# A change to a kernel

A Trainium2 kernel in raw Bass. Each change is traced through the code before it is run; then its result is given, and at the end why.

## The inputs

From the reference program:

~~~python
kernel_name = 'mk_cond_resid_d1_seqx_r2_3a38c0'
_drawn_inputs = setup_inputs
def setup_inputs(seed: int=0):
    np.random.seed(seed)
    _w = jnp.asarray
    def _rec_inputs():
        import jax
        import jax.numpy as jnp
        _rk = jax.random.key(seed)
        x = -0.0003929 + 0.9999 * jax.random.normal(jax.random.fold_in(_rk, 1), (8, 1024, 512), jnp.float32)
        _lenS = 1024 - jax.random.randint(jax.random.fold_in(_rk, 7), (8,), 0, max(1, 1024 // 4) + 1, jnp.int32)
        _lenS2 = 1024 - jax.random.randint(jax.random.fold_in(_rk, 8), (8,), 0, max(1, 1024 // 4) + 1, jnp.int32)
        itok_BxS_2_50255 = jax.random.randint(jax.random.fold_in(_rk, 11), (8, 1024), 2, 25128, jnp.int32)
        cond_1024 = -0.00920427 + 1.00102 * jax.random.normal(jax.random.fold_in(_rk, 12), (8, 512), jnp.float32)
        return (x, itok_BxS_2_50255, cond_1024)
    x, itok_BxS_2_50255, cond_1024 = _rec_inputs()
    def _L0_cond_setup():
        import jax, jax.numpy as jnp
        import numpy as np
        HASH_PRIME = 5099
        MIN_CAPACITY = 4
        key = jax.random.key(seed)
        ks = jax.random.split(key, 8)
        B, T, D, F, E = (8, 1024, 512, 1024, 16)
        return {'x': jax.random.normal(ks[0], (B, T, D), dtype=jnp.float32), 'token_ids': jax.random.randint(ks[1], (B, T), 0, 50257, dtype=jnp.int32), 'shift_state': jax.random.normal(ks[2], (B, D), dtype=jnp.float32), 'time_maa_k': jax.random.uniform(ks[3], (D,), dtype=jnp.float32), 'time_maa_r': jax.random.uniform(ks[4], (D,), dtype=jnp.float32), 'w_recept': jax.random.normal(ks[5], (D, D), dtype=jnp.float32) * 0.02, 'w_key': jax.random.normal(ks[6], (E, D, F), dtype=jnp.float32) * 0.02, 'w_value': jax.random.normal(ks[7], (E, F, D), dtype=jnp.float32) * 0.02}
    _L0_cond_all = _L0_cond_setup()
    _L0_cond_in = {k: v for k, v in _L0_cond_all.items() if k in ('time_maa_k', 'time_maa_r', 'w_recept', 'w_key', 'w_value')}
    del _L0_cond_all
    return {'x': x, 'itok_BxS_2_50255': itok_BxS_2_50255, 'cond_1024': cond_1024, 'L0_cond_time_maa_k': _L0_cond_in['time_maa_k'], 'L0_cond_time_maa_r': _L0_cond_in['time_maa_r'], 'L0_cond_w_recept': _L0_cond_in['w_recept'], 'L0_cond_w_key': _L0_cond_in['w_key'], 'L0_cond_w_value': _L0_cond_in['w_value']}
def setup_inputs(seed=0):
    import zlib
    import numpy as np
    out = dict(_drawn_inputs(seed))
    spreads = {}
    factors = {'cond_1024': 8.0, 'L0_cond_time_maa_r': 8.0, 'L0_cond_w_recept': 6.101}
    for name, (base, spread) in spreads.items():
        noise = np.random.default_rng([zlib.crc32(name.encode()), seed]).standard_normal(out[name].shape)
        drawn = base * np.exp(spread * noise) if base else spread * noise
        out[name] = jnp.asarray(drawn.astype(out[name].dtype))
    for name, factor in factors.items():
        out[name] = (out[name] * factor).astype(out[name].dtype)
    return out
~~~

## The kernel

This version passes the check below.

~~~python
import math
from contextlib import ExitStack
import concourse.bass as bass
from concourse import mybir
F32 = mybir.dt.float32
F32R = mybir.dt.float32r
BF16 = mybir.dt.bfloat16
I32 = mybir.dt.int32
ALU = mybir.AluOpType
ACT = mybir.ActivationFunctionType
AX_X = mybir.AxisListType.X
HASH_PRIME = 5099
P = 128
RAW_SLOTS = 3
H_SLOTS = 3
X_SLOTS = 3
BLOCK = 32
MIX_SLOTS = 5
WARM = 9
R_BANKS = 7
HALF = 256
def moe_token_shift(nc, x, pairs, xs_t, ids, maa_k, maa_r, w_recept_t, w_key, w_value, out, gates):
    B, T = ids.shape
    E, D, F = w_key.shape
    N = B * T
    C = N // E
    J = N // P
    ST = C // P
    A = N // P
    G = N // C
    Q = P // BLOCK
    DQ = D // Q
    SB = C // BLOCK
    GB = T // C
    KD, KF = D // P, F // P
    assert E & (E - 1) == 0 and E * C == N and T & (T - 1) == 0 and T % J == 0 and T % C == 0
    assert D == 512 and F == 2 * D and ST == KD == Q == 4 and KF == 8 and G == 16
    assert DQ == KD * BLOCK
    unhash = pow(HASH_PRIME, -1, E)
    CHUNK = F
    FPC = CHUNK // D
    NCH = KD + KF // FPC
    N_CONST = 6
    PE_COUNT, PE_DROP = 7, 13
    DVE_ROUTE = (1, 3, 4, 5, 7, 8, 9, 10, 12, 13, 15, 16, 19, 52)
    FIRST_XK = (56, 57, 58, 59, 60, 61, 62, 63)
    FIRST_KEY = (46, 49, 52, 55)
    FIRST_TILE = (0, 1, 1, 1, 1, 2, 3)
    LATE_TILES = 6
    with ExitStack() as ctx:
        def sb(name, shape, dt):
            return ctx.enter_context(nc.sbuf_tensor(name, shape, dt))
        def psum(name):
            return ctx.enter_context(nc.psum_tensor(name, [P, 512], F32))
        def sem(name):
            return ctx.enter_context(nc.semaphore(name))
        maar = sb("maar", [P, KD], F32)
        keep_r = sb("keep_r", [P, KD], F32)
        warm = sb("warm", [P, 512], BF16)
        maak = sb("maak", [P, KD], F32)
        sigmoid_table = sb("sigmoid_table", [P, 1], F32)
        tok_id = sb("tok_id", [P, J], I32)
        place = sb("place", [P, J], I32)
        tok_q = sb("tok_q", [P, Q * A], I32)
        lane_i = sb("lane_i", [P, 1], I32)
        quarter_i = sb("quarter_i", [P, 1], I32)
        quarter = sb("quarter", [P, 1], F32)
        mask = sb("mask", [P, A], F32)
        row_tok = sb("row_tok", [P, A], I32)
        row_pair = sb("row_pair", [P, E * SB], I32)
        raw = sb("raw", [P, RAW_SLOTS, CHUNK], F32)
        gate = sb("gate", [P, ST, D], F32)
        phase1_words = []
        with ExitStack() as phase1:
            def p1(name, shape, dt=F32):
                phase1_words.append(math.prod(shape[1:]))
                return phase1.enter_context(nc.sbuf_tensor(name, shape, dt))
            xT = p1("xT", [P, X_SLOTS, KD, 1 + C])
            wr_raw = p1("wr_raw", [P, KD, D])
            wr_hi = p1("wr_hi", [P, KD, D], F32R)
            wr_lo = p1("wr_lo", [P, KD, D], F32R)
            mix = p1("mix", [P, MIX_SLOTS, C])
            xr_hi = p1("xr_hi", [P, 2, KD, C], F32R)
            xr_lo = p1("xr_lo", [P, 2, KD, C], F32R)
        pair_odd = sb("pair_odd", [P, SB, 2 * DQ], F32)
        wv_hi = sb("wv_hi", [P, KF, D], F32R)
        wv_lo = sb("wv_lo", [P, KF, D], F32R)
        hid = sb("hid", [P, H_SLOTS, C], F32)
        h_hi = sb("h_hi", [P, KF, C], F32R)
        h_lo = sb("h_lo", [P, KF, C], F32R)
        sb("phase1_rest", [P, sum(phase1_words) - 4 * KF * C - H_SLOTS * C - SB * 2 * DQ], F32)
        with ExitStack() as routing:
            def rt(name, shape, dt=F32):
                return routing.enter_context(nc.sbuf_tensor(name, shape, dt))
            residue = rt("residue", [P, E], I32)
            residue_b = rt("residue_b", [P, E], BF16)
            segment = rt("segment", [P, E, J], BF16)
            onehot = rt("onehot", [P, E, J], BF16)
            cum = rt("cum", [P, E, J])
            prod = rt("prod", [P, E, J])
            tri = rt("tri", [P, P], BF16)
            ones = rt("ones", [P, P], BF16)
            totals = rt("totals", [P, E], BF16)
            drop_total = rt("drop_total", [P, 1], BF16)
            wide = {name: rt(name, [P, J], dt) for name, dt in (
                ("id_i", I32), ("id_low", I32), ("id_low_b", BF16), ("e_i", I32), ("e_f", F32),
                ("slot_keep", F32), ("within", F32), ("keep", F32), ("drop", F32), ("drop_cum", F32),
                ("drop_rank", F32), ("slot_drop", F32), ("slot_i", I32),
                ("b_i", I32), ("a_i", I32), ("ones_j", F32))}
            slot_base = rt("slot_base", [P, E])
            off = rt("off", [P, E])
            filled = rt("filled", [P, E])
            empty = rt("empty", [P, E])
            empty_incl = rt("empty_incl", [P, E])
            empty_excl = rt("empty_excl", [P, E])
            slot_pos = rt("slot_pos", [P, ST])
        id_i = wide["id_i"][:, :]
        wk_hi = sb("wk_hi", [P, KD, F], F32R)
        wk_lo = sb("wk_lo", [P, KD, F], F32R)
        xrow = sb("xrow", [P, ST, D], F32)
        pair_even = sb("pair_even", [P, SB, 2 * DQ], F32)
        prev_t = sb("prev_t", [P, 2, C], F32)
        cur_t = sb("cur_t", [P, 2, C], F32)
        xk_hi = sb("xk_hi", [P, KD, C], F32R)
        xk_lo = sb("xk_lo", [P, KD, C], F32R)
        pair = [pair_even, pair_odd]
        acc = [psum(f"acc{i}") for i in range(R_BANKS)]
        rt_bank = psum("rt_bank")
        def r_bank(n):
            return acc[(n + (R_BANKS - G * ST % R_BANKS)) % R_BANKS]
        count_ps = rt_bank[:, 0:2 * E]
        drop_ps = rt_bank[:, 2 * E:2 * E + 1]
        slot_tok = nc.dram_tensor("slot_tok", (N, 1), I32, kind="Internal").ap()
        s_ids = sem("s_ids")
        s_maar = sem("s_maar")
        s_warm = sem("s_warm")
        s_keep = sem("s_keep")
        s_x_half = sem("s_x_half")
        s_wr_half = sem("s_wr_half")
        s_diff = sem("s_diff")
        s_mix_half = sem("s_mix_half")
        s_maak = sem("s_maak")
        s_wrec = [sem(f"s_wrec{k}") for k in range(KD)]
        s_raw = [sem(f"s_raw{i}") for i in range(RAW_SLOTS)]
        s_x = [[sem(f"s_x{b}{k}") for k in range(KD)] for b in range(X_SLOTS)]
        s_store = [sem(f"s_store{t}") for t in range(ST)]
        s_cur = [sem(f"s_cur{t}") for t in range(ST)]
        s_pair = [sem(f"s_pair{b}") for b in range(2)]
        s_pair_first = [sem(f"s_pair_first{h}") for h in range(2)]
        s_gat = [sem(f"s_gat{t}") for t in range(ST)]
        s_scat = [sem(f"s_scat{t}") for t in range(ST)]
        s_zero = sem("s_zero")
        s_table = sem("s_table")
        s_const = sem("s_const")
        s_route = sem("s_route")
        s_totals = sem("s_totals")
        s_drops = sem("s_drops")
        s_count = sem("s_count")
        s_place = sem("s_place")
        s_row_tok = sem("s_row_tok")
        s_put = [sem(f"s_put{i}") for i in range(4)]
        s_tok = sem("s_tok")
        s_rows = sem("s_rows")
        s_wrhi = sem("s_wrhi")
        s_wrlo = sem("s_wrlo")
        s_base = sem("s_base")
        s_base_half = sem("s_base_half")
        s_mix = sem("s_mix")
        s_rhi = sem("s_rhi")
        s_rlo = sem("s_rlo")
        s_R = sem("s_R")
        s_chunk = sem("s_chunk")
        s_sig = sem("s_sig")
        s_whi = sem("s_whi")
        s_wlo = sem("s_wlo")
        s_first_block = sem("s_first_block")
        s_first_diff = sem("s_first_diff")
        s_first_xk = sem("s_first_xk")
        s_first_xhi = sem("s_first_xhi")
        s_first_xlo = sem("s_first_xlo")
        s_block = sem("s_block")
        s_xdiff = sem("s_xdiff")
        s_xk = sem("s_xk")
        s_xhi = sem("s_xhi")
        s_xlo = sem("s_xlo")
        s_U = sem("s_U")
        s_relu = sem("s_relu")
        s_sq = sem("s_sq")
        s_hhi = sem("s_hhi")
        s_hlo = sem("s_hlo")
        s_D = sem("s_D")
        s_y = sem("s_y")
        s_res = sem("s_res")
        def await_mixed(eng, n):
            if n < 2:
                eng.wait_ge(s_mix_half, 2 * n + 2)
            else:
                eng.wait_ge(s_mix, n - 1)
        def await_high(eng, n, halves=2):
            eng.wait_ge(s_rhi, 2 * n + halves if n < 2 else n + 3)
        block = ctx.enter_context(nc.Block())
        @block.sync
        def _(sp):
            def load_group(g, k):
                if g >= X_SLOTS:
                    await_mixed(sp, KD * (g - X_SLOTS) + k)
                first = g * C + g // GB
                sp.dma_start(xT[:, g % X_SLOTS, k, :],
                             xs_t[k * P:(k + 1) * P, first:first + 1 + C]).then_inc(
                                 s_x[g % X_SLOTS][k], 16)
            def store_gates(g):
                for t in range(ST):
                    sp.wait_ge(s_sig, g * ST + t + 1)
                    sp.dma_start(gates[g * C + t * P:g * C + (t + 1) * P, :],
                                 gate[:, t, :]).then_inc(s_store[t], 16)
            key = w_key.rearrange("e (k p) f -> e k p f", p=P)
            value = w_value.rearrange("e (c i p) d -> e c p i d", p=P, i=FPC)
            def load_weight(n):
                e, c = divmod(n, NCH)
                if n >= RAW_SLOTS:
                    sp.wait_ge(s_wlo, n - RAW_SLOTS + 1)
                slot = raw[:, n % RAW_SLOTS, :]
                if c < KD:
                    sp.dma_start(slot, key[e, c]).then_inc(s_raw[n % RAW_SLOTS], 16)
                else:
                    sp.dma_start(slot.rearrange("p (i d) -> p i d", i=FPC),
                                 value[e, c - KD]).then_inc(s_raw[n % RAW_SLOTS], 16)
            sp.dma_start(xT[:, 0, 0, 0:1 + HALF], xs_t[0:P, 0:1 + HALF]).then_inc(s_x_half, 16)
            sp.dma_start(xT[:, 0, 0, 1 + HALF:1 + C], xs_t[0:P, 1 + HALF:1 + C]).then_inc(s_x[0][0], 16)
            sp.dma_start(wr_raw[:, 0, HALF:D], w_recept_t[0:P, HALF:D]).then_inc(s_wrec[0], 16)
            for k in range(1, KD):
                if k >= 2:
                    sp.wait_ge(s_wrec[k - 2], 16)
                load_group(0, k)
                sp.dma_start(wr_raw[:, k, :], w_recept_t[k * P:(k + 1) * P, :]).then_inc(s_wrec[k], 16)
                if k == 1:
                    sp.dma_start(id_i, ids.rearrange("b (q j) -> (b q) j", j=J)).then_inc(s_ids, 16)
            sp.wait_ge(s_wrec[KD - 2], 16)
            for k in range(KD):
                load_group(1, k)
            sp.dma_start(maak[:, :], maa_k[:, :]).then_inc(s_maak, 16)
            for n in range(RAW_SLOTS):
                load_weight(n)
            for k in range(KD):
                load_group(2, k)
            for g in range(G):
                if g + X_SLOTS < G:
                    for k in range(KD):
                        load_group(g + X_SLOTS, k)
                for c in range(KD):
                    if FIRST_KEY[c] // KD == g:
                        load_weight(RAW_SLOTS + c)
                store_gates(g)
            for n in range(RAW_SLOTS + KD, E * NCH):
                load_weight(n)
            for t in range(ST):
                sp.wait_ge(s_scat[t], 16 * E)
        @block.gpsimd
        def _(pool):
            small_ints = {"allow_small_or_imprecise_dtypes": True}
            pool.memset(warm[:, :], 0.0).then_inc(s_warm, 1)
            pool.iota(residue[:, :], [[unhash, E]], base=0, channel_multiplier=0).then_inc(s_table, 1)
            pool.wait_ge(s_maar, 16)
            pool.tensor_scalar(keep_r[:, :], maar[:, :], -1.0, 1.0, ALU.mult, ALU.add).then_inc(s_keep, 1)
            pool.memset(segment[:, :, :], 1.0).then_inc(s_zero, 1)
            pool.wait_ge(s_zero, 1)
            pool.memset(segment[:, :, 0:1], 0.0).then_inc(s_table, 1)
            pool.memset(tri[:, :], 1.0).then_inc(s_zero, 1)
            pool.memset(ones[:, :], 1.0).then_inc(s_const, 1)
            pool.wait_ge(s_zero, 2)
            pool.affine_select(out=tri[:, :], in_=tri[:, :], compare_op=ALU.is_gt, fill=0.0,
                               base=0, pattern=[[1, P]], channel_multiplier=-1).then_inc(s_const, 1)
            pool.iota(slot_base[:, :], [[C, E]], base=-1, channel_multiplier=0,
                      **small_ints).then_inc(s_const, 1)
            pool.memset(wide["ones_j"][:, :], 1.0).then_inc(s_const, 1)
            pool.iota(lane_i[:, :], [[0, 1]], base=0, channel_multiplier=1).then_inc(s_const, 1)
            pool.iota(slot_pos[:, :], [[P, ST]], base=0, channel_multiplier=1,
                      **small_ints).then_inc(s_const, 1)
            pool.iota(tok_id[:, :], [[1, J]], base=0, channel_multiplier=J).then_inc(s_zero, 1)
            def gather(table, e, t, rows, dst, s):
                a = e * ST + t
                pool.indirect_dma_start(dst, None, table,
                                        bass.IndirectOffsetOnAxis(rows[:, a:a + 1], 0)).then_inc(s, 16)
            def gather_cur(e, t):
                if e > 0:
                    pool.wait_ge(s_scat[t], 16 * e)
                gather(x, e, t, row_tok, xrow[:, t, :], s_cur[t])
            def gather_gate(e, t):
                if e > 0:
                    pool.wait_ge(s_res, (e - 1) * ST + t + 1)
                gather(gates, e, t, row_tok, gate[:, t, :], s_gat[t])
            def gather_pairs(e):
                if e == 2:
                    pool.wait_ge(s_first_block, 4 * KD)
                elif e > 2:
                    pool.wait_ge(s_block, 2 * KD * (e - 2))
                for i in range(SB):
                    a = e * SB + i
                    pool.indirect_dma_start(pair[e % 2][:, i, :], None, pairs,
                                            bass.IndirectOffsetOnAxis(row_pair[:, a:a + 1], 0)).then_inc(
                                                s_pair[e % 2] if e > 0 else s_pair_first[2 * i // SB], 16)
            def scatter(e, t):
                a = e * ST + t
                pool.wait_ge(s_res, e * ST + t + 1)
                pool.indirect_dma_start(out, bass.IndirectOffsetOnAxis(row_tok[:, a:a + 1], 0),
                                        xrow[:, t, :], None).then_inc(s_scat[t], 16)
            pool.wait_ge(s_zero, 3)
            pool.wait_ge(s_place, 1)
            for j in range(J):
                pool.indirect_dma_start(slot_tok, bass.IndirectOffsetOnAxis(place[:, j:j + 1], 0),
                                        tok_id[:, j:j + 1], None).then_inc(s_put[j % 4], 16)
            for i in range(4):
                pool.wait_ge(s_put[i], 16 * J // 4)
            for q in range(Q):
                lanes = slice(q * BLOCK, (q + 1) * BLOCK)
                pool.dma_start(tok_q[lanes, :].rearrange("r (b a) -> r b a", b=Q),
                               slot_tok.rearrange("(b r a) o -> r b (a o)", b=Q, r=BLOCK)).then_inc(s_tok, 16)
            pool.dma_start(row_tok[:, :], slot_tok.rearrange("(p a) o -> p (a o)", p=P)).then_inc(s_row_tok, 16)
            pool.wait_ge(s_rows, 1)
            gather_pairs(0)
            pool.wait_ge(s_row_tok, 16)
            for t in range(ST):
                gather_cur(0, t)
            await_mixed(pool, G * KD - 1)
            gather_pairs(1)
            for t in range(ST):
                pool.wait_ge(s_store[t], 16 * G)
            for t in range(ST):
                gather_gate(0, t)
            for e in range(E):
                if e + 2 < E:
                    gather_pairs(e + 2)
                for t in range(ST):
                    scatter(e, t)
                    if e + 1 < E:
                        gather_gate(e + 1, t)
                        if t > 0:
                            gather_cur(e + 1, t - 1)
                if e + 1 < E:
                    gather_cur(e + 1, ST - 1)
                if e + 2 == E:
                    pool.drain()
        def weight_dst(n, key, value):
            c = n % NCH
            return key[:, c, :] if c < KD else value[:, (c - KD) * FPC:(c - KD + 1) * FPC, :].rearrange(
                "p i d -> p (i d)")
        @block.scalar
        def _(act):
            def base_xr(n):
                g, k = divmod(n, KD)
                act.wait_ge(s_x[g % X_SLOTS][k], 16 * (g // X_SLOTS + 1))
                if g == 0:
                    act.wait_ge(s_keep, 1)
                if n >= MIX_SLOTS:
                    act.wait_ge(s_rlo, n - MIX_SLOTS + 1)
                act.activation(mix[:, n % MIX_SLOTS, :], xT[:, g % X_SLOTS, k, 1:1 + C], ACT.Copy,
                               scale=keep_r[:, k:k + 1]).then_inc(s_base, 1)
            def split_xr(g, k):
                n = g * KD + k
                await_mixed(act, n)
                if g >= 2:
                    if k < KD - 1:
                        act.wait_ge(s_chunk, (KD - 1) * (g - 2) + k + 1)
                    else:
                        act.wait_ge(s_R, ST * (g - 1))
                act.copy(xr_hi[:, g % 2, k, :], mix[:, n % MIX_SLOTS, :]).then_inc(s_rhi, 1)
            def sigmoids(g, tiles):
                for t in tiles:
                    act.wait_ge(s_R, g * ST + t + 1)
                    if g > 0:
                        act.wait_ge(s_store[t], 16 * g)
                    act.activation(gate[:, t, :], r_bank(g * ST + t)[:, :], ACT.Sigmoid).then_inc(s_sig, 1)
            def split_weight(n):
                e, c = divmod(n, NCH)
                act.wait_ge(s_raw[n % RAW_SLOTS], 16 * (n // RAW_SLOTS + 1))
                if n == 0:
                    act.wait_ge(s_place, 1)
                if e > 0 and c == 0:
                    act.wait_ge(s_U, KF * e)
                if e > 0 and c == KD:
                    act.wait_ge(s_D, ST * e)
                act.copy(weight_dst(n, wk_hi, wv_hi), raw[:, n % RAW_SLOTS, :]).then_inc(s_whi, 1)
            def split_first_xk(i):
                half, k = divmod(i, KD)
                cols = slice(half * HALF, (half + 1) * HALF)
                act.wait_ge(s_first_xk, i + 1)
                act.copy(xk_hi[:, k, cols], prev_t[:, k % 2, cols]).then_inc(s_first_xhi, 1)
            def split_xk(e, k):
                act.wait_ge(s_xk, (e - 1) * KD + k + 1)
                act.wait_ge(s_U, KF * e)
                act.copy(xk_hi[:, k, :], prev_t[:, k % 2, :]).then_inc(s_xhi, 1)
            def relu(n):
                act.wait_ge(s_U, n + 1)
                if n >= H_SLOTS:
                    act.wait_ge(s_hlo, n - H_SLOTS + 1)
                act.activation(hid[:, n % H_SLOTS, :], acc[n % 4][:, :], ACT.Relu).then_inc(s_relu, 1)
            def split_hidden(n):
                act.wait_ge(s_sq, n + 1)
                act.copy(h_hi[:, n % KF, :], hid[:, n % H_SLOTS, :]).then_inc(s_hhi, 1)
            def split_w_recept(k):
                act.wait_ge(s_wrec[k], 16)
                act.copy(wr_hi[:, k, :], wr_raw[:, k, :]).then_inc(s_wrhi, 1)
            act.dma_start(maar[:, :], maa_r[:, :]).then_inc(s_maar, 16)
            act.dma_start(wr_raw[:, 0, 0:HALF], w_recept_t[0:P, 0:HALF]).then_inc(s_wr_half, 16)
            act.wait_ge(s_warm, 1)
            act.activation(sigmoid_table[:, :], warm[:, 0:1], ACT.Sigmoid)
            act.wait_ge(s_wr_half, 16)
            act.copy(wr_hi[:, 0, 0:HALF], wr_raw[:, 0, 0:HALF])
            act.wait_ge(s_wrec[0], 16)
            act.copy(wr_hi[:, 0, HALF:D], wr_raw[:, 0, HALF:D]).then_inc(s_wrhi, 1)
            halves = (slice(0, HALF), slice(HALF, C))
            for i, h in enumerate(halves):
                act.wait_ge(s_mix_half, i + 1)
                act.copy(xr_hi[:, 0, 0, h], mix[:, 0, h]).then_inc(s_rhi, 1)
            act.wait_ge(s_x[0][1], 16)
            act.wait_ge(s_keep, 1)
            for h in halves:
                act.activation(mix[:, 1, h], xT[:, 0, 1, 1 + h.start:1 + h.stop], ACT.Copy,
                               scale=keep_r[:, 1:2]).then_inc(s_base_half, 1)
            split_w_recept(1)
            for i, h in enumerate(halves):
                act.wait_ge(s_mix_half, 3 + i)
                act.copy(xr_hi[:, 0, 1, h], mix[:, 1, h]).then_inc(s_rhi, 1)
            base_xr(2)
            for k in range(2, KD):
                split_w_recept(k)
                split_xr(0, k)
                base_xr(k + 1)
            for g in range(G):
                for k in range(KD):
                    if g + 1 < G:
                        if (g + 1) * KD + k + 1 < G * KD:
                            base_xr((g + 1) * KD + k + 1)
                        split_xr(g + 1, k)
                    if g * KD + k in FIRST_KEY:
                        split_weight(FIRST_KEY.index(g * KD + k))
                    if g * KD + k in FIRST_XK:
                        split_first_xk(FIRST_XK.index(g * KD + k))
                    if k == FIRST_TILE[min(g, len(FIRST_TILE) - 1)]:
                        sigmoids(g, (0,))
                    if g < LATE_TILES and k == FIRST_TILE[g] + 1:
                        sigmoids(g, (1, 2, 3))
                    elif g > LATE_TILES and k == 0:
                        sigmoids(g - 1, (1, 2, 3))
            sigmoids(G - 1, (1, 2, 3))
            for e in range(E):
                for m in range(KF):
                    n = e * KF + m
                    relu(n)
                    if m > 0:
                        split_hidden(n - 1)
                    if m < NCH - KD:
                        split_weight(e * NCH + KD + m)
                split_hidden(n)
                if e + 1 < E:
                    w = (e + 1) * NCH
                    for k in range(KD):
                        split_weight(w + k)
                        split_xk(e + 1, k)
        @block.vector
        def _(dve):
            steps = [0]
            v = {name: t[:, :] for name, t in wide.items()}
            def step(ins, read_next=True):
                steps[0] += 1
                ins.then_inc(s_route, 1)
                if read_next:
                    dve.wait_ge(s_route, steps[0])
            def over_j(w):
                return w[:, :].unsqueeze(2).to_broadcast([P, w.shape[1], J])
            def over(w, n):
                return w.unsqueeze(1).to_broadcast([P, n, w.shape[1]])
            by_token = prod[:, :, :].rearrange("p e j -> p (e j)").rearrange("p (j e) -> p j e", e=E)
            def residues():
                dve.wait_ge(s_table, 1)
                step(dve.tensor_scalar(residue[:, :], residue[:, :], E - 1, None, ALU.bitwise_and))
                step(dve.tensor_copy(residue_b[:, :], residue[:, :]), False)
            def routing():
                dve.wait_ge(s_ids, 16)
                step(dve.tensor_scalar(v["id_low"], v["id_i"], E - 1, None, ALU.bitwise_and))
                step(dve.tensor_copy(v["id_low_b"], v["id_low"]))
                step(dve.tensor_tensor(onehot[:, :, :], over(v["id_low_b"], E), over_j(residue_b),
                                       ALU.is_equal))
                yield
                dve.wait_ge(s_table, 2)
                dve.wait_ge(s_const, N_CONST)
                step(dve.tensor_tensor_scan(cum[:, :, :].rearrange("p e j -> p (e j)"),
                                            segment[:, :, :].rearrange("p e j -> p (e j)"),
                                            onehot[:, :, :].rearrange("p e j -> p (e j)"), 0.0,
                                            ALU.mult, ALU.add))
                dve.tensor_copy(totals[:, :], cum[:, :, J - 1]).then_inc(s_totals, 1)
                yield
                step(dve.tensor_scalar(v["e_i"], v["id_low"], HASH_PRIME % E, None, ALU.mult))
                step(dve.tensor_scalar(v["e_i"], v["e_i"], E - 1, None, ALU.bitwise_and))
                step(dve.tensor_copy(v["e_f"], v["e_i"]), False)
                yield
                dve.wait_ge(s_count, 1)
                step(dve.tensor_tensor(off[:, :], count_ps[:, 0:E], slot_base[:, :], ALU.add), False)
                step(dve.tensor_scalar(filled[:, :], count_ps[:, E:2 * E], float(C), None, ALU.min))
                step(dve.tensor_tensor(cum[:, :, :], cum[:, :, :], over_j(off), ALU.add), False)
                step(dve.tensor_scalar(empty[:, :], filled[:, :], -1.0, float(C), ALU.mult, ALU.add))
                yield
                step(dve.tensor_tensor(by_token.rearrange("p j e -> p e j"), cum[:, :, :], onehot[:, :, :],
                                       ALU.mult), False)
                step(dve.tensor_tensor_scan(empty_incl[:, :], v["ones_j"][:, 0:E], empty[:, :], 0.0,
                                            ALU.mult, ALU.add))
                yield
                step(dve.tensor_reduce(v["slot_keep"], by_token, AX_X, ALU.add), False)
                step(dve.tensor_tensor(empty_excl[:, :], empty_incl[:, :], empty[:, :], ALU.subtract))
                yield
                step(dve.scalar_tensor_tensor(v["within"], v["e_f"], -float(C), v["slot_keep"],
                                              ALU.mult, ALU.add))
                step(dve.tensor_scalar(v["drop"], v["within"], float(C), None, ALU.is_ge))
                step(dve.tensor_tensor_scan(v["drop_cum"], v["ones_j"], v["drop"], 0.0, ALU.mult,
                                            ALU.add))
                dve.tensor_copy(drop_total[:, :], v["drop_cum"][:, J - 1:J]).then_inc(s_drops, 1)
                yield
                step(dve.tensor_scalar(v["keep"], v["within"], float(C), None, ALU.is_lt))
                step(dve.tensor_tensor(v["slot_keep"], v["slot_keep"], v["keep"], ALU.mult), False)
                yield
                dve.wait_ge(s_count, 2)
                step(dve.tensor_scalar(v["drop_rank"], v["drop_cum"], drop_ps[:, 0:1], -1.0,
                                       ALU.add, ALU.add))
                step(dve.tensor_tensor(by_token, v["drop_rank"].unsqueeze(2).to_broadcast([P, J, E]),
                                       over(empty_excl[:, :], J), ALU.is_ge))
                yield
                step(dve.tensor_tensor(by_token, by_token, over(filled[:, :], J), ALU.mult))
                yield
                step(dve.tensor_reduce(v["slot_drop"], by_token, AX_X, ALU.add))
                yield
                step(dve.tensor_tensor(v["slot_drop"], v["slot_drop"], v["drop_rank"], ALU.add))
                step(dve.tensor_tensor(v["slot_drop"], v["slot_drop"], v["drop"], ALU.mult))
                step(dve.tensor_tensor(v["slot_i"], v["slot_keep"], v["slot_drop"], ALU.add))
                step(dve.tensor_scalar(v["a_i"], v["slot_i"], P.bit_length() - 1, None,
                                       ALU.logical_shift_right), False)
                step(dve.tensor_scalar(v["b_i"], v["slot_i"], P - 1, None, ALU.bitwise_and))
                dve.scalar_tensor_tensor(place[:, :], v["b_i"], A, v["a_i"], ALU.mult,
                                         ALU.add).then_inc(s_place, 1)
                yield
                step(dve.tensor_tensor(mask[:, :].rearrange("p (e t) -> p e t", t=ST),
                                       slot_pos[:, :].unsqueeze(1).to_broadcast([P, E, ST]),
                                       filled[:, :].unsqueeze(2).to_broadcast([P, E, ST]), ALU.is_lt))
                step(dve.tensor_scalar(quarter_i[:, :], lane_i[:, :], BLOCK.bit_length() - 1, None,
                                       ALU.logical_shift_right))
                step(dve.tensor_copy(quarter[:, :], quarter_i[:, :]))
                yield
                dve.wait_ge(s_tok, 16 * Q)
                dve.tensor_scalar(row_pair[:, :].rearrange("p (a b) -> p b a", b=Q),
                                  tok_q[:, :].rearrange("p (b a) -> p b a", b=Q), float(Q),
                                  quarter[:, 0:1], ALU.mult, ALU.add).then_inc(s_rows, 1)
                yield
            def mix_xr(g, k):
                n = g * KD + k
                slot = mix[:, n % MIX_SLOTS, :]
                dve.wait_ge(s_base, n - 1)
                dve.scalar_tensor_tensor(slot, xT[:, g % X_SLOTS, k, 0:C], maar[:, k:k + 1], slot,
                                         ALU.mult, ALU.add).then_inc(s_mix, 1)
            def split_xr(n):
                g, k = divmod(n, KD)
                await_high(dve, n)
                dve.tensor_tensor(xr_lo[:, g % 2, k, :], mix[:, n % MIX_SLOTS, :],
                                  xr_hi[:, g % 2, k, :].bitcast(F32), ALU.subtract).then_inc(s_rlo, 1)
            def split_weight(n):
                dve.wait_ge(s_whi, n + 1)
                dve.tensor_tensor(weight_dst(n, wk_lo, wv_lo), raw[:, n % RAW_SLOTS, :],
                                  weight_dst(n, wk_hi, wv_hi).bitcast(F32), ALU.subtract).then_inc(s_wlo, 1)
            def mix_first_xk(i):
                half, c = divmod(i, KD)
                blocks, cols = slice(half * SB // 2, (half + 1) * SB // 2), slice(half * HALF, (half + 1) * HALF)
                prev, cur = prev_t[:, c % 2, cols], cur_t[:, c % 2, cols]
                if c == 0:
                    dve.wait_ge(s_pair_first[half], 16 * SB // 2)
                if c >= 2:
                    dve.wait_ge(s_first_xlo, i - 1)
                for part, dst in enumerate((prev, cur)):
                    first = part * DQ + c * BLOCK
                    dve.transpose(dst.rearrange("p (s r) -> p s r", r=BLOCK),
                                  pair[0][:, blocks, first:first + BLOCK]).then_inc(s_first_block, 1)
                dve.wait_ge(s_first_block, 2 * i + 2)
                dve.tensor_tensor(prev, prev, cur, ALU.subtract).then_inc(s_first_diff, 1)
                dve.wait_ge(s_first_diff, i + 1)
                dve.scalar_tensor_tensor(prev, prev, maak[:, c:c + 1], cur,
                                         ALU.mult, ALU.add).then_inc(s_first_xk, 1)
            def split_first_xk(i):
                half, k = divmod(i, KD)
                cols = slice(half * HALF, (half + 1) * HALF)
                dve.wait_ge(s_first_xhi, i + 1)
                dve.tensor_tensor(xk_lo[:, k, cols], prev_t[:, k % 2, cols], xk_hi[:, k, cols].bitcast(F32),
                                  ALU.subtract).then_inc(s_first_xlo, 1)
            def mix_xk(e, c):
                n = (e - 1) * KD + c
                prev, cur = prev_t[:, c % 2, :], cur_t[:, c % 2, :]
                if c == 0:
                    dve.wait_ge(s_pair[e % 2], 16 * SB * (e // 2 + e % 2))
                if n >= 2:
                    dve.wait_ge(s_xlo, n - 1)
                elif n == 0:
                    dve.wait_ge(s_first_xlo, 2 * KD)
                for half, dst in enumerate((prev, cur)):
                    first = half * DQ + c * BLOCK
                    dve.transpose(dst.rearrange("p (s r) -> p s r", r=BLOCK),
                                  pair[e % 2][:, :, first:first + BLOCK]).then_inc(s_block, 1)
                dve.wait_ge(s_block, 2 * n + 2)
                dve.tensor_tensor(prev, prev, cur, ALU.subtract).then_inc(s_xdiff, 1)
                dve.wait_ge(s_xdiff, n + 1)
                dve.scalar_tensor_tensor(prev, prev, maak[:, c:c + 1], cur,
                                         ALU.mult, ALU.add).then_inc(s_xk, 1)
            def split_xk(e, k):
                dve.wait_ge(s_xhi, (e - 1) * KD + k + 1)
                dve.tensor_tensor(xk_lo[:, k, :], prev_t[:, k % 2, :], xk_hi[:, k, :].bitcast(F32),
                                  ALU.subtract).then_inc(s_xlo, 1)
            def square(n):
                dve.wait_ge(s_relu, n + 1)
                h = hid[:, n % H_SLOTS, :]
                dve.tensor_tensor(h, h, h, ALU.mult).then_inc(s_sq, 1)
            def split_hidden(n):
                dve.wait_ge(s_hhi, n + 1)
                dve.tensor_tensor(h_lo[:, n % KF, :], hid[:, n % H_SLOTS, :],
                                  h_hi[:, n % KF, :].bitcast(F32), ALU.subtract).then_inc(s_hlo, 1)
            def result(e, t):
                n = e * ST + t
                dve.wait_ge(s_D, n + 1)
                dve.wait_ge(s_gat[t], 16 * (e + 1))
                dve.wait_ge(s_cur[t], 16 * (e + 1))
                dve.scalar_tensor_tensor(gate[:, t, :], acc[t][:, :], mask[:, n:n + 1], gate[:, t, :],
                                         ALU.mult, ALU.mult).then_inc(s_y, 1)
                dve.wait_ge(s_y, n + 1)
                dve.tensor_tensor(xrow[:, t, :], gate[:, t, :], xrow[:, t, :], ALU.add).then_inc(s_res, 1)
            def first_xr():
                halves = (slice(0, HALF), slice(HALF, C))
                here = [xT[:, 0, 0, 1 + h.start:1 + h.stop] for h in halves]
                for i, h in enumerate(halves):
                    dve.wait_ge((s_x_half, s_x[0][0])[i], 16)
                    dve.tensor_tensor(mix[:, 0, h], xT[:, 0, 0, h], here[i], ALU.subtract).then_inc(s_diff, 1)
                dve.wait_ge(s_maar, 16)
                for i, h in enumerate(halves):
                    dve.wait_ge(s_diff, i + 1)
                    dve.scalar_tensor_tensor(mix[:, 0, h], mix[:, 0, h], maar[:, 0:1], here[i],
                                             ALU.mult, ALU.add).then_inc(s_mix_half, 1)
                dve.wait_ge(s_wrhi, 1)
                dve.tensor_tensor(wr_lo[:, 0, :], wr_raw[:, 0, :], wr_hi[:, 0, :].bitcast(F32),
                                  ALU.subtract).then_inc(s_wrlo, 1)
                dve.wait_ge(s_mix_half, 2)
                await_high(dve, 0)
                dve.tensor_tensor(xr_lo[:, 0, 0, :], mix[:, 0, :], xr_hi[:, 0, 0, :].bitcast(F32),
                                  ALU.subtract).then_inc(s_rlo, 1)
            def second_xr():
                for i, h in enumerate((slice(0, HALF), slice(HALF, C))):
                    dve.wait_ge(s_base_half, i + 1)
                    dve.scalar_tensor_tensor(mix[:, 1, h], xT[:, 0, 1, h], maar[:, 1:2], mix[:, 1, h],
                                             ALU.mult, ALU.add).then_inc(s_mix_half, 1)
            route = routing()
            residues()
            first_xr()
            second_xr()
            mixed = 2
            for r in range(1 - KD, G * KD):
                n = r + KD
                while mixed < min(G * KD, n + (1 if n < KD else 2)):
                    mix_xr(*divmod(mixed, KD))
                    mixed += 1
                if r < 0:
                    dve.wait_ge(s_wrhi, n + 1)
                    dve.tensor_tensor(wr_lo[:, n, :], wr_raw[:, n, :], wr_hi[:, n, :].bitcast(F32),
                                      ALU.subtract).then_inc(s_wrlo, 1)
                if n < G * KD:
                    split_xr(n)
                if r in FIRST_KEY:
                    split_weight(FIRST_KEY.index(r))
                if r in DVE_ROUTE:
                    next(route)
                if r in FIRST_XK:
                    i = FIRST_XK.index(r)
                    if i == 0:
                        dve.wait_ge(s_maak, 16)
                    if i == KD:
                        split_first_xk(i - 1)
                    mix_first_xk(i)
                    if i > 0 and i != KD:
                        split_first_xk(i - 1)
            split_first_xk(2 * KD - 1)
            for e in range(E):
                for m in range(KF):
                    n = e * KF + m
                    square(n)
                    if m > 0:
                        split_hidden(n - 1)
                    if m < NCH - KD:
                        split_weight(e * NCH + KD + m)
                    elif m in (4, 6) and e + 1 < E:
                        mix_xk(e + 1, (m - 4) // 2)
                split_hidden(n)
                if e + 1 == E:
                    for t in range(ST):
                        result(e, t)
                    continue
                w = (e + 1) * NCH
                split_weight(w)
                split_xk(e + 1, 0)
                mix_xk(e + 1, 2)
                result(e, 0)
                split_weight(w + 1)
                split_xk(e + 1, 1)
                mix_xk(e + 1, 3)
                result(e, 1)
                split_weight(w + 2)
                split_xk(e + 1, 2)
                result(e, 2)
                split_weight(w + 3)
                split_xk(e + 1, 3)
                result(e, 3)
        @block.tensor
        def _(pe):
            def triple(bank, hi, lo, m_hi, m_lo, first, last):
                pe.matmul(bank[:, :], hi, m_hi, start=first, stop=False)
                pe.matmul(bank[:, :], hi, m_lo, start=False, stop=False)
                return pe.matmul(bank[:, :], lo, m_hi, start=False, stop=last)
            def warm_up():
                pe.wait_ge(s_warm, 1)
                for i in range(WARM):
                    pe.matmul(acc[0][:, :], warm[:, 0:P], warm[:, :], start=True, stop=True)
            def first_receptance(k):
                pe.wait_ge(s_wrhi, k + 1)
                for t in range(ST):
                    if t % 2 == 0:
                        await_high(pe, k, 1 + t // 2)
                    pe.matmul(r_bank(t)[:, :], xr_hi[:, 0, k, t * P:(t + 1) * P], wr_hi[:, k, :],
                              start=(k == 0), stop=False)
                pe.wait_ge(s_wrlo, k + 1)
                for t in range(ST):
                    pe.matmul(r_bank(t)[:, :], xr_hi[:, 0, k, t * P:(t + 1) * P], wr_lo[:, k, :],
                              start=False, stop=False)
                pe.wait_ge(s_rlo, k + 1)
                for t in range(ST):
                    mm = pe.matmul(r_bank(t)[:, :], xr_lo[:, 0, k, t * P:(t + 1) * P], wr_hi[:, k, :],
                                   start=False, stop=False)
                mm.then_inc(s_chunk, 1)
            def receptance(g, k):
                pe.wait_ge(s_rlo, g * KD + k + 1)
                if g == 0:
                    pe.wait_ge(s_wrlo, k + 1)
                for t in range(ST):
                    n = g * ST + t
                    if k == 0 and n >= R_BANKS:
                        pe.wait_ge(s_sig, n - R_BANKS + 1)
                    rows = slice(t * P, (t + 1) * P)
                    mm = triple(r_bank(n), xr_hi[:, g % 2, k, rows], xr_lo[:, g % 2, k, rows],
                                wr_hi[:, k, :], wr_lo[:, k, :], k == 0, k == KD - 1)
                    if k == KD - 1:
                        mm.then_inc(s_R, 1)
                    elif t == ST - 1:
                        mm.then_inc(s_chunk, 1)
            def count():
                pe.wait_ge(s_totals, 1)
                pe.matmul(count_ps[:, 0:E], tri[:, :], totals[:, :], start=True, stop=True)
                pe.matmul(count_ps[:, E:2 * E], ones[:, :], totals[:, :], start=True,
                          stop=True).then_inc(s_count, 1)
            def count_drops():
                pe.wait_ge(s_drops, 1)
                pe.matmul(drop_ps[:, 0:1], tri[:, :], drop_total[:, :], start=True,
                          stop=True).then_inc(s_count, 1)
            def up(e, m):
                n = e * KF + m
                if m >= 4:
                    pe.wait_ge(s_relu, n - 3)
                elif e == 0:
                    pe.wait_ge(s_sig, G * ST - R_BANKS + m + 1)
                else:
                    pe.wait_ge(s_y, (e - 1) * ST + m + 1)
                cols = slice(m * P, (m + 1) * P)
                for k in range(KD):
                    if m == 0:
                        pe.wait_ge(s_wlo, e * NCH + k + 1)
                        if e == 0:
                            pe.wait_ge(s_first_xlo, KD + k + 1)
                        else:
                            pe.wait_ge(s_xlo, (e - 1) * KD + k + 1)
                    mm = triple(acc[m % 4], wk_hi[:, k, cols], wk_lo[:, k, cols], xk_hi[:, k, :],
                                xk_lo[:, k, :], k == 0, k == KD - 1)
                mm.then_inc(s_U, 1)
            def down(e, t):
                pe.wait_ge(s_relu, e * KF + 5 + t)
                rows = slice(t * P, (t + 1) * P)
                for k in range(KF):
                    if t == 0:
                        if k % FPC == 0:
                            pe.wait_ge(s_wlo, e * NCH + KD + k // FPC + 1)
                        pe.wait_ge(s_hlo, e * KF + k + 1)
                    mm = triple(acc[t], h_hi[:, k, rows], h_lo[:, k, rows], wv_hi[:, k, :], wv_lo[:, k, :],
                                k == 0, k == KF - 1)
                mm.then_inc(s_D, 1)
            warm_up()
            for g in range(G):
                for k in range(KD):
                    if g == 0 and k < KD - 1:
                        first_receptance(k)
                    else:
                        receptance(g, k)
                    for part, at in ((count, PE_COUNT), (count_drops, PE_DROP)):
                        if g * KD + k == at:
                            part()
            for e in range(E):
                for m in range(KF):
                    up(e, m)
                for t in range(ST):
                    down(e, t)
def kernel(**inputs):
    import numpy as _np
    import concourse.bacc as _bacc
    from concourse import mybir as _mybir
    from concourse.bass_utils import run_bass_kernel_spmd as _run
    x = _np.asarray(inputs["x"])
    cond = _np.asarray(inputs["cond_1024"])
    w_key = _np.asarray(inputs["L0_cond_w_key"])
    B, T, D = x.shape
    E, _, F = w_key.shape
    xs = _np.concatenate([cond[:, None, :], x], axis=1)
    q, c, r = P // BLOCK, D // P, BLOCK
    arrays = {
        "x": _np.ascontiguousarray(x).reshape(B * T, D),
        "pairs": _np.stack([xs[:, :-1].reshape(B, T, q, D // q), x.reshape(B, T, q, D // q)],
                           axis=3).reshape(B * T * q, 2 * D // q),
        "xs_t": _np.ascontiguousarray(xs.reshape(B * (T + 1), D).T),
        "token_ids": _np.ascontiguousarray(inputs["itok_BxS_2_50255"]),
        "time_maa_k": _np.ascontiguousarray(
            _np.asarray(inputs["L0_cond_time_maa_k"]).reshape(q, c, r).transpose(0, 2, 1)).reshape(P, c),
        "time_maa_r": _np.ascontiguousarray(
            _np.asarray(inputs["L0_cond_time_maa_r"]).reshape(c, P).T),
        "w_recept_t": _np.ascontiguousarray(_np.asarray(inputs["L0_cond_w_recept"]).T),
        "w_key": _np.ascontiguousarray(
            w_key.reshape(E, q, c, r, F).transpose(0, 2, 1, 3, 4)).reshape(E, D, F),
        "w_value": _np.ascontiguousarray(inputs["L0_cond_w_value"]),
    }
    nc = _bacc.Bacc("TRN2", target_bir_lowering=False, num_devices=1)
    args = [nc.dram_tensor(name, a.shape, _mybir.dt.from_np(a.dtype), kind="ExternalInput").ap()
            for name, a in arrays.items()]
    out = nc.dram_tensor("out", (B * T, D), _mybir.dt.float32, kind="ExternalOutput").ap()
    gates = nc.dram_tensor("gates", (B * T, D), _mybir.dt.float32, kind="Internal").ap()
    moe_token_shift(nc, *args, out, gates)
    r = _run(nc, [arrays], core_ids=[0])
    return r.results[0]["out"].reshape(B, T, D)
~~~

## The check

Each version is built for the chip and then run in the instruction-level simulator with its race detector on. The run must end, and the outputs must be finite and agree with the reference within bounds. A version can fail by a data race, a semaphore race, a deadlock, NaN or inf, wrong values, a read of memory that it has not written, or a refusal by the build. The simulator fills memory that was never written with NaN and refuses most reads of bytes that still belong to an earlier tile.

## Change 1, to the kernel above

~~~diff
--- before.py
+++ after.py
@@ -41,11 +41,11 @@
     FPC = CHUNK // D
     NCH = KD + KF // FPC
     N_CONST = 6
-    PE_COUNT, PE_DROP = 7, 13
-    DVE_ROUTE = (1, 3, 4, 5, 7, 8, 9, 10, 12, 13, 15, 16, 19, 52)
-    FIRST_XK = (56, 57, 58, 59, 60, 61, 62, 63)
+    PE_COUNT, PE_DROP = 7, 12
+    DVE_ROUTE = (1, 3, 4, 5, 6, 7, 8, 9, 11, 12, 13, 14, 17, 51)
+    FIRST_XK = (57, 58, 59, 60, 61, 62, 63)
     FIRST_KEY = (46, 49, 52, 55)
-    FIRST_TILE = (0, 1, 1, 1, 1, 2, 3)
+    FIRST_TILE = (0, 1, 1, 1, 2, 2, 3)
     LATE_TILES = 6
     with ExitStack() as ctx:
         def sb(name, shape, dt):
@@ -311,14 +311,11 @@
                                         tok_id[:, j:j + 1], None).then_inc(s_put[j % 4], 16)
             for i in range(4):
                 pool.wait_ge(s_put[i], 16 * J // 4)
-            for q in range(Q):
-                lanes = slice(q * BLOCK, (q + 1) * BLOCK)
-                pool.dma_start(tok_q[lanes, :].rearrange("r (b a) -> r b a", b=Q),
-                               slot_tok.rearrange("(b r a) o -> r b (a o)", b=Q, r=BLOCK)).then_inc(s_tok, 16)
-            pool.dma_start(row_tok[:, :], slot_tok.rearrange("(p a) o -> p (a o)", p=P)).then_inc(s_row_tok, 16)
+            pool.dma_start(tok_q[:, :], slot_tok.rearrange("(r a) o -> r (a o)", r=BLOCK).unsqueeze(0)
+                           .to_broadcast([Q, BLOCK, Q * A])).then_inc(s_tok, 16)
             pool.wait_ge(s_rows, 1)
             gather_pairs(0)
-            pool.wait_ge(s_row_tok, 16)
+            pool.wait_ge(s_row_tok, Q)
             for t in range(ST):
                 gather_cur(0, t)
             await_mixed(pool, G * KD - 1)
@@ -531,10 +528,10 @@
                 step(dve.tensor_tensor(v["slot_drop"], v["slot_drop"], v["drop_rank"], ALU.add))
                 step(dve.tensor_tensor(v["slot_drop"], v["slot_drop"], v["drop"], ALU.mult))
                 step(dve.tensor_tensor(v["slot_i"], v["slot_keep"], v["slot_drop"], ALU.add))
-                step(dve.tensor_scalar(v["a_i"], v["slot_i"], P.bit_length() - 1, None,
+                step(dve.tensor_scalar(v["a_i"], v["slot_i"], BLOCK.bit_length() - 1, None,
                                        ALU.logical_shift_right), False)
-                step(dve.tensor_scalar(v["b_i"], v["slot_i"], P - 1, None, ALU.bitwise_and))
-                dve.scalar_tensor_tensor(place[:, :], v["b_i"], A, v["a_i"], ALU.mult,
+                step(dve.tensor_scalar(v["b_i"], v["slot_i"], BLOCK - 1, None, ALU.bitwise_and))
+                dve.scalar_tensor_tensor(place[:, :], v["b_i"], Q * A, v["a_i"], ALU.mult,
                                          ALU.add).then_inc(s_place, 1)
                 yield
                 step(dve.tensor_tensor(mask[:, :].rearrange("p (e t) -> p e t", t=ST),
@@ -544,10 +541,13 @@
                                        ALU.logical_shift_right))
                 step(dve.tensor_copy(quarter[:, :], quarter_i[:, :]))
                 yield
-                dve.wait_ge(s_tok, 16 * Q)
-                dve.tensor_scalar(row_pair[:, :].rearrange("p (a b) -> p b a", b=Q),
-                                  tok_q[:, :].rearrange("p (b a) -> p b a", b=Q), float(Q),
-                                  quarter[:, 0:1], ALU.mult, ALU.add).then_inc(s_rows, 1)
+                dve.wait_ge(s_tok, 16)
+                dve.tensor_scalar(row_pair[:, :], tok_q[:, :], float(Q), quarter[:, 0:1], ALU.mult,
+                                  ALU.add).then_inc(s_rows, 1)
+                for q in range(Q):
+                    lanes = slice(q * BLOCK, (q + 1) * BLOCK)
+                    dve.tensor_copy(row_tok[lanes, :], tok_q[lanes, :].rearrange(
+                        "p (a b) -> p b a", b=Q)[:, q, :]).then_inc(s_row_tok, 1)
                 yield
             def mix_xr(g, k):
                 n = g * KD + k
~~~

### Trace

1. The diff, in order.
- `PE_COUNT, PE_DROP` becomes 7, 12: the place of `count_drops` on the tensor queue (`s_drops`, `s_count`, `rt_bank`).
- `DVE_ROUTE` gets new positions.
- `FIRST_XK` becomes `(57, 58, 59, 60, 61, 62, 63)`, used by the scalar and vector streams (`s_first_*`, `prev_t`, `cur_t`, `xk_hi`, `xk_lo`).
- `FIRST_TILE[4]` goes from 1 to 2.
- One broadcast DMA fills `tok_q`; the DMA into `row_tok` is gone; the pool waits `s_row_tok` for Q.
- `a_i`, `b_i` and `place` use BLOCK and Q * A.
- `row_pair` is computed without a permutation; four copies write `row_tok`, one `s_row_tok` increment each.

2. Sizes: N = 8192, E = 16, C = 512, J = A = 64, Q = 4, SB = 16, Q * A = 256, KD = 4, G = 16.

3. Drop count. The seventh `next(route)` holds `s_drops` and falls at r = 8. The ninth, at r = 11, holds `dve.wait_ge(s_count, 2)`. The tensor queue reaches `count_drops` after receptance index 12, which needs `s_rlo` 13. `split_xr(12)` runs at r = 8, where n = r + KD = 12, before the wait. Receptance (3, 0) with n = 15 also needs `s_sig` 9, from `sigmoids(2, (0,))` at g = 2, k = 1; before it the scalar queue needs `s_mix` 12 for `split_xr(3, 1)`, and the vector stream has mixed past index 13 by r = 11. No cycle. The first count is similar: totals at r = 3, the wait at r = 5, and `s_rlo` 8 from `split_xr(7)` at r = 3.

4. Does the generator run out of yields? `routing()` yields at onehot, totals, e_f, empty, empty_incl, empty_excl, drop_total, keep, drop_rank's comparison, the product, the reduce, place, quarter and rows: 14. The new `DVE_ROUTE` has 14 entries. They match.

5. `FIRST_TILE[4]` = 2: `sigmoids(4, (0,))` moves to g = 4, k = 2, and tiles 1 to 3 to k = 3, since `k == FIRST_TILE[g] + 1` with g < 6. Receptance (5, 0) with n = 23 needs `s_sig` 17. Ahead of that sigmoid stand `base_xr(23)`, needing `s_rlo` 19, and `split_xr(5, 2)`, needing `s_chunk` 12. Chunk 12 ends group 3's counted chunks, before receptance (5, 0). At k = 3, `split_xr(5, 3)` needs `s_R` 16, also group 3. That closes.

6. Index meaning. For slot s, `place` = (s & 31) * 256 + (s >> 5). `tok_q[q*32 + r, a]` receives `slot_tok[r*256 + a]`, the token of slot a*32 + r. For pairs, a = e*16 + i gives slot e*512 + i*32 + r, the row of expert e, block i. Adding the lane's quarter after multiplying by 4 gives the right row of `pairs`. For `row_tok`, column a of lanes q reads `tok_q` column 4a + q, thus slot (4a + q)*32 + r = a*128 + q*32 + r. For a = 0, q = 3, r = 31 this is 127; for a = 63 it is 8191. Correct.

7. DMA operands: the destination is [128, 256] and the source [4, 32, 256], 32768 elements each. Would the builder refuse the differing ranks? The printed lines show no such check; only the counts can be compared, and they agree. The partition walk is on the destination's dim 0, and a source may repeat, as the Trainium skill's DMA page says. The source is DRAM. This remains a small uncertainty.

8. Ordering of the new accesses. `dve.wait_ge(s_tok, 16)` waits for the full increment of the single DMA. The copies read `tok_q` after it, on the same queue, and start at partitions 0, 32, 64, 96. Each writes different partitions. The pool's first `row_tok` use, `gather_cur(0, t)`, follows `pool.wait_ge(s_row_tok, Q)` with four completions. `quarter` is awaited by its `step`. `row_pair` is covered by `s_rows`. The DMA's read of `slot_tok` follows all four `s_put` waits. No remaining line uses the removed DMA's increment.

9. Routing memory is reused by `wk_hi` and its neighbours. The last reads of routing tensors fall at r = 17 (`slot_pos`, `filled`), while the first weight split is at r = 46. The piece at r = 51 reads `tok_q` and `quarter`, outside that region. No overlap.

10. `FIRST_XK` held eight entries, 56 to 63, for two halves by four k. It now holds 57, 58, 59, 60, 61, 62, 63: seven. Does another line supply item 7? The vector loop runs r from -3 to 63:
- r = 57: i = 0, `mix_first_xk(0)`.
- r = 58: i = 1, mix 1, split 0.
- r = 60: i = 3, mix 3 (needs `s_first_xlo` 2), split 2.
- r = 61: i = 4 = KD, split 3, then mix 4.
- r = 62: i = 5, mix 5, split 4.
- r = 63: i = 6, mix 6 (needs `s_first_xlo` 5, which is met), split 5.
No call makes `mix_first_xk(7)`, and none makes `split_first_xk(6)`.

11. After the loop the vector stream calls `split_first_xk(2 * KD - 1)`, whose first line is `dve.wait_ge(s_first_xhi, i + 1)` with i = 7: it needs 8. The only increment of `s_first_xhi` is in the scalar stream's `split_first_xk(i)`, called under `if g * KD + k in FIRST_XK`, for i = 0 to 6. The total is 7. Could the scalar stream's later code add one? Its expert loop increments `s_xhi`, another semaphore. The wait is never met.

12. The other streams also stop. `s_first_xlo` ends at 6, while `up(0, 0)` waits `KD + k + 1`: k = 1 needs 6, k = 2 needs 7. The scalar stream's `relu(0)` needs `s_U` 1, which never comes. The pool's `gather_pairs(2)` needs `s_first_block` 16, and seven mixes give 14. All of this holds on every schedule.

13. Could a race come before it? The accesses new before r = 63 were ordered in steps 8 and 9. The second mix half begins at i = 4 with its own `s_pair_first[1]` wait, and `prev_t` reuse is guarded by `s_first_xlo`. Nothing earlier appears.

14. Weighing: the missing eighth entry leaves the vector queue waiting for 8 on a semaphore that ends at 7, a certain hang. The only competitor is a refusal of the broadcast DMA's shapes, which no printed line establishes. The forecast is a deadlock shortly after the receptance phase.

Verdict before the run: it deadlocks (chance of passing: 2 in 100).

### Result

The version deadlocked.

~~~text
DeadlockException: Deadlock detected!
simulate(): machine quiescent with 31 timeline(s) still parked — deadlock:
  core 0 I-2935: parked on SemWait { wait: SyncWait { sync_type: semaphore, id: 185, ant_name: Some("s_U"), wait_mode: sem_ge_imm, wait_value: Some(1), wait_reg: None }, receive_overhead_ns: 8 }
  core 0 I-318: parked on SemWait { wait: SyncWait { sync_type: semaphore, id: 174, ant_name: Some("s_wlo"), wait_mode: sem_ge_imm, wait_value: Some(5), wait_reg: None }, receive_overhead_ns: 0 }
  core 0 I-4449: parked on SemWait { wait: SyncWait { sync_type: semaphore, id: 178, ant_name: Some("s_first_xhi"), wait_mode: sem_ge_imm, wait_value: Some(8), wait_reg: None }, receive_overhead_ns: 7 }
[cut]
~~~

## Trying a fix

Steps 10 and 11 found this fault: I-4449 waits for `s_first_xhi` 8 because seven `FIRST_XK` entries replace `2 * KD`. I-2935, waiting for `s_U` 1, follows by step 12. Both streams index that tuple, so restoring its eighth position supplies item 7 and splits 6 and 7.

~~~diff
--- before.py
+++ after.py
@@ -44,5 +44,5 @@
     PE_COUNT, PE_DROP = 7, 12
     DVE_ROUTE = (1, 3, 4, 5, 6, 7, 8, 9, 11, 12, 13, 14, 17, 51)
-    FIRST_XK = (57, 58, 59, 60, 61, 62, 63)
+    FIRST_XK = (56, 57, 58, 59, 60, 61, 62, 63)
     FIRST_KEY = (46, 49, 52, 55)
     FIRST_TILE = (0, 1, 1, 1, 2, 2, 3)
~~~

With positions 56 to 63, i runs from 0 to 7 in both streams, so `s_first_xhi` and `s_first_xlo` reach 8 and `s_first_block` reaches 16. Position 56 lies after the pairs' rows at r = 51 and the last first key at 55. The remaining risk is a value or race fault in the new `row_tok` path that the hang hid; steps 6 and 8 hold on recounting, so a pass is expected. Chance of passing: 94 in 100.

The patched version passed the check.

The pass confirms that eight positions let the run end with good values and no reported race; the patched version was not run on a chip. The patch cures the fault and gives up one part of the change, the later start of the first mixes at 57. Another place to mend would be after the loops, with mix 7 and split 6 added on the vector queue and split 7 on the scalar queue (not run). The run did not test the broadcast DMA, the `row_tok` copies or the moved routing positions one by one.

## Why change 1 failed

The deciding rule comes from the code: a wait above the total of all increments never ends. A chip would hang too: the Trainium skill's page "Debugging Trainium Hangs" names unsatisfiable semaphore waits as a cause (not run). Before the change, eight entries, 56 to 63, gave each of the two halves its `KD` items and so protected these lines.

The trace in hindsight. The forecast was right. Step 11 decided it, after step 10 counted the entries, and the result prints the wait that it names. The `s_U` wait of step 12 is printed as well; the `s_wlo` wait for 5 was not foreseen. The patched version keeps the broadcast DMA, the `row_tok` copies and the moved routing positions, so its pass settles for the checker the doubt of step 7, which rested on builder behaviour not printed. It also agrees with steps 3, 5, 6 and 8. No second fault showed.

To carry over. When a schedule tuple is shortened and its positions index work items, compare its length with the number of items that the later hard-coded calls and waits expect: a call for item 7, counted from 0, needs eight.
